# A change to a kernel

A Trainium2 kernel in Tile. Each change is traced through the code before it is run; then its result is given, and at the end why.

## The inputs

From the reference program:

~~~python
kernel_name = 'mk_gps_d1_gnn_r8_0d03de'
~~~

The reference program's inputs, by name, type and shape:

~~~text
x: float32 [6250, 256]
src: int32 [100000]
dst: int32 [100000]
L0_gnn_W1: float32 [256, 256]
L0_gnn_b1: float32 [256]
L0_gnn_W2: float32 [256, 256]
L0_gnn_b2: float32 [256]
L0_mix_kln_weight: float32 [8, 1, 32]
L0_mix_kln_bias: float32 [8, 1, 32]
L0_mix_vln_weight: float32 [8, 1, 32]
L0_mix_vln_bias: float32 [8, 1, 32]
L0_ffn_gate_w: float32 [256, 8]
L0_ffn_gate_b: float32 [8]
L0_ffn_w1: float32 [8, 256, 1024]
L0_ffn_b1: float32 [8, 1024]
L0_ffn_w2: float32 [8, 1024, 256]
L0_ffn_b2: float32 [8, 256]
~~~

## The kernel

This version passes the check below. Parts that the changes do not touch are left out, as marked.

~~~python
from contextlib import ExitStack
import concourse.bass as bass
import concourse.tile as tile
from concourse import mybir
from concourse._compat import with_exitstack
F32 = mybir.dt.float32
BF16 = mybir.dt.bfloat16
I32 = mybir.dt.int32
AF = mybir.ActivationFunctionType
OP = mybir.AluOpType
AX = mybir.AxisListType
ET = mybir.EngineType
P = 128
N = 6250
D = 256
NT = 49
LAST = N - (NT - 1) * P
G = 7
NG = NT // G
DZ = 3 * D
DW = DZ + 2
E_N = 100000
KTOP = 1 << 30
SR, SG = 98, 8
SW = SG * P
REM = E_N - (SR - 1) * SW
PSRC = 54 * P
PAD = 224.0
NB = NT
J0 = 22
JP = J0 // 2
NC = JP + 1
GT = 10
GE = GT * P
NW = NB * NC
SRT = (SR + 2) * SW
NSC = (E_N + P - 1) // P
AW = D + 1
RW = 2 * D + 2
NOV = (NT + 1) * P
H, HC = 8, 32
NE, F = 8, 1024
FC = F // P
CAP = 977
SLOTS = NE * CAP
CT = (CAP + P - 1) // P
CLAST = CAP - (CT - 1) * P
EPS = 1e-5
NZ = 19
NM = 8
NR = 2
FMAX = 3.4028234663852886e38
def rows(t):
    return P if t < NT - 1 else LAST
@with_exitstack
def gnn_mix_moe_kernel(ctx: ExitStack, tc: tile.TileContext, x, src, dst, w1t, b1g, w2t, b2g,
                       kw, kb, vw, vb, gate_w, gate_b, fw1, fb1, fw2, fb2, out):
    nc = tc.nc
    dram = ctx.enter_context(tc.tile_pool(name="dram", bufs=1, space=bass.MemoryType.DRAM))
    z_d = dram.tile([NT * P, DZ], BF16, name="z_d")
    srt_d = dram.tile([SRT], I32, name="srt_d")
    st_d = dram.tile([64 * NC, 1], I32, name="st_d")
    ovf_d = dram.tile([NOV, AW], F32, name="ovf_d")
    buf_d = dram.tile([SLOTS + NT * P, RW], F32, name="buf_d")
    const = ctx.enter_context(tc.tile_pool(name="const", bufs=1))
    jp = const.tile([P, P], I32, name="jp")
    nc.gpsimd.iota(jp, pattern=[[1, P]], base=0, channel_multiplier=-1)
    ident = const.tile([P, P], F32, name="ident")
    nc.vector.tensor_scalar(ident, jp, 0.0, None, op0=OP.is_equal)
    before = const.tile([P, P], BF16, name="before")
    nc.vector.tensor_scalar(before, jp, 0.0, None, op0=OP.is_gt)
    minus = const.tile([P, P], BF16, name="minus")
    nc.vector.tensor_scalar(minus, ident, -1.0, None, op0=OP.mult)
    ones_b = const.tile([P, P], BF16, name="ones_b")
    nc.vector.memset(ones_b, 1.0)
    ones_f = const.tile([P, P], F32, name="ones_f")
    nc.vector.memset(ones_f, 1.0)
    iot = const.tile([P, 2 * P], I32, name="iot")
    nc.gpsimd.iota(iot, pattern=[[1, 2 * P]], base=0, channel_multiplier=0)
    lane = const.tile([P, P], F32, name="lane")
    nc.vector.tensor_copy(lane, iot[:, :P])
    rev = const.tile([P, NE], F32, name="rev")
    nc.vector.tensor_scalar(rev, iot[:, :NE], -1.0, float(NE), op0=OP.mult, op1=OP.add)
    tok_i = const.tile([P, NT], I32, name="tok_i")
    nc.gpsimd.iota(tok_i, pattern=[[P, NT]], base=SLOTS, channel_multiplier=1)
    tok = const.tile([P, NT], F32, name="tok")
    nc.vector.tensor_copy(tok, tok_i)
    num = const.tile([P, NT], F32, name="num")
    nc.vector.tensor_scalar(num, tok, -float(SLOTS), None, op0=OP.add)
    eps = const.tile([P, 1], F32, name="eps")
    nc.vector.memset(eps, EPS)
    mv1 = const.tile([P, NT, 2], F32, name="mv1")
    rs1 = const.tile([P, NT], F32, name="rs1")
    nm1 = const.tile([P, NT], F32, name="nm1")
    st_r = const.tile([1, NW], I32, name="st_r")
    nscan = const.tile([1, 1], I32, name="nscan")
    gw = const.tile([P, 2, NE], F32, name="gw")
    gb = const.tile([P, NE], F32, name="gb")
    fb1_s = const.tile([P, NE * FC], F32, name="fb1_s")
    wc = const.tile([P, 2, D], F32, name="wc")
    bias = const.tile([P, D], F32, name="bias")
    kwc = const.tile([P, 2], F32, name="kwc")
    kbc = const.tile([P, 2], F32, name="kbc")
    vwr = const.tile([P, D], F32, name="vwr")
    vbr = const.tile([P, D], F32, name="vbr")
    wgt_p = ctx.enter_context(tc.tile_pool(name="wgt", bufs=2))
    zs_ = ExitStack()
    z_p = zs_.enter_context(tc.tile_pool(name="z", bufs=1))
    z_s = z_p.tile([P, J0, DW], BF16, name="z_s")
    def load_x(t, t0, n):
        full = n if t0 + n < NT else n - 1
        if full < n:
            nc.vector.memset(t[:, n - 1, :], 0.0)
        if full:
            nc.sync.dma_start(t[:, :full, :],
                              x[t0 * P:(t0 + full) * P, :].rearrange("(t p) d -> p t d", p=P))
        if full < n:
            nc.sync.dma_start(t[:LAST, n - 1, :], x[(NT - 1) * P:, :])
    with tc.tile_pool(name="early", bufs=1) as ep, tc.tile_pool(name="work", bufs=2) as wp, \
            tc.tile_pool(name="eps", bufs=1, space=bass.MemoryType.PSUM) as pp:
        s_i = ep.tile([SR, SW], I32, name="s_i")
        d_i = ep.tile([SR, SW], I32, name="d_i")
        for t, a, v, eng in ((s_i, src, PSRC, nc.sync), (d_i, dst, 0, nc.scalar)):
            nc.vector.memset(t[96:SR, REM:], v)
            eng.dma_start(t[:96, :], a[:96 * SW].rearrange("(r w) -> r w", w=SW))
            eng.dma_start(t[96:97, :], a[None, 96 * SW:97 * SW])
            eng.dma_start(t[97:98, :REM], a[None, 97 * SW:])
        w2s = ep.tile([P, 2, D], F32, name="w2s")
# ... lines 129 to 131 left out
        bias2 = ep.tile([P, D], F32, name="bias2")
# ... lines 133 to 141 left out
        zero = ep.tile([P, RW], F32, name="zero")
        nc.gpsimd.memset(zero, 0.0)
        nc.gpsimd.memset(zero[:, RW - 1:], float(NT * P))
        nz = SLOTS // P
        nc.scalar.dma_start(buf_d[:nz * P, :].rearrange("(t p) d -> p t d", p=P),
                            zero[:, None, :].to_broadcast([P, nz, RW]))
        nc.scalar.dma_start(buf_d[nz * P:SLOTS, :], zero[:SLOTS - nz * P, :])
        nc.scalar.dma_start(ovf_d.rearrange("(t p) d -> p t d", p=P),
                            zero[:, None, :AW].to_broadcast([P, NT + 1, AW]))
        padk = ep.tile([2, SW], F32, name="padk")
        nc.gpsimd.memset(padk, PAD)
        nc.scalar.dma_start(srt_d[SR * SW:].rearrange("(r w) -> r w", w=SW), padk.bitcast(I32))
        nc.gpsimd.memset(z_s[:, :, DZ:], 1.0)
        kx = ep.tile([SR, SW], F32, name="kx")
        ky = ep.tile([SR, SW], F32, name="ky")
        kxi, kyi = kx.bitcast(I32), ky.bitcast(I32)
        nc.vector.tensor_scalar(kyi, s_i, 7, 20, op0=OP.logical_shift_right, op1=OP.logical_shift_left)
        nc.vector.tensor_scalar(kxi, d_i, 7, KTOP, op0=OP.logical_shift_left, op1=OP.bitwise_or)
        nc.vector.tensor_tensor(kxi, kxi, kyi, op=OP.bitwise_or)
# ... lines 161 to 163 left out
        HS = SW // 2
        halves = (slice(0, HS), slice(HS, SW))
        def pairs(a, b, j, mirror=False):
            a = a.rearrange("r (m q) -> r m q", q=2 * j)
            b = b.rearrange("r (m q) -> r m q", q=2 * j)
            lo, hi = a[:, :, :j], a[:, :, j:]
            if mirror:
                hi = hi[:, :, ::-1]
            nc.vector.tensor_tensor(b[:, :, :j], lo, hi, op=OP.min)
            nc.vector.tensor_tensor(b[:, :, j:], lo, hi, op=OP.max)
        def step(j, mirror=False):
            nonlocal cur, oth
            pairs(cur, oth, j, mirror)
            cur, oth = oth, cur
        def last_steps():
            nonlocal cur, oth
            for hf in halves:
                a, b = cur, oth
                for j in (4, 2, 1):
                    pairs(a[:, hf], b[:, hf], j)
                    a, b = b, a
            cur, oth = oth, cur
        for k in range(10):
            step(1 << k, True)
            for i in reversed(range(3 if k == 9 else 0, k)):
                step(1 << i)
        last_steps()
        for q in range(1, 8):
            B = 1 << q
            h = B // 2
            pn = pp.tile([P, SG, P], F32, name="pn")
            pr = pp.tile([P, SG, P], F32, name="pr")
            for k, hf in enumerate(halves):
                nc.scalar.copy(oth[:, hf], cur[:, hf][:, ::-1])
                for g in range(4 * k, 4 * k + 4):
                    nc.tensor.transpose(pn[:, g, :SR], cur[:, g * P:(g + 1) * P], ident[:SR, :SR])
                for g in range(4 * k, 4 * k + 4):
                    nc.tensor.transpose(pr[:, (g + 4) % 8, :SR], oth[:, g * P:(g + 1) * P], ident[:SR, :SR])
            c, o = (ep.tile([P, SG, SR], F32, name=f"c{i}") for i in range(2))
            low = wp.tile([P, SG, 64], F32, name="low", bufs=1)
# ... lines 204 to 206 left out
            if nb:
# ... lines 208 to 211 left out
                for b in (slice(0, SG // 2), slice(SG // 2, SG)):
                    nc.scalar.copy(l[:, b], v[:, b, :, :h])
                    nc.vector.tensor_tensor(t[:, b, :, :h], l[:, b], w[:, b, :, h:][:, :, :, ::-1], op=OP.min)
                    nc.vector.tensor_tensor(t[:, b, :, h:], l[:, b, :, ::-1], w[:, b, :, h:], op=OP.max)
            n = max(0, rem - h)
            if n:
                i0 = s + B - rem
                l = low[:, :, nb * h:nb * h + n]
                nc.scalar.copy(l, pn[:, :, i0:i0 + n])
                nc.vector.tensor_tensor(c[:, :, i0:i0 + n], l, pr[:, :, s + h:SR][:, :, ::-1], op=OP.min)
                nc.vector.tensor_tensor(c[:, :, s + h:], l[:, :, ::-1], pr[:, :, s + h:SR], op=OP.max)
                if i0 > s:
                    nc.scalar.copy(c[:, :, s:i0], pn[:, :, s:i0])
            elif rem:
                nc.scalar.copy(c[:, :, s:], pn[:, :, s:SR])
            j = h // 2
            while j:
# ... lines 229 to 231 left out
                nc.vector.tensor_tensor(w[:, :, :, :j], v[:, :, :, :j], v[:, :, :, j:], op=OP.min)
                nc.vector.tensor_tensor(w[:, :, :, j:], v[:, :, :, :j], v[:, :, :, j:], op=OP.max)
                n = max(0, SR - s - j)
                if n:
                    nc.vector.tensor_tensor(o[:, :, s:s + n], c[:, :, s:s + n], c[:, :, s + j:], op=OP.min)
                    nc.vector.tensor_tensor(o[:, :, s + j:], c[:, :, s:s + n], c[:, :, s + j:], op=OP.max)
                e = min(s + j, SR)
                if e > s + n:
                    nc.scalar.copy(o[:, :, s + n:e], c[:, :, s + n:e])
                c, o = o, c
                j //= 2
# ... lines 243 to 245 left out
            pt = pp.tile([P, SG, P], F32, name="pn")
            lo = wp.tile([SR, SG, P // 2], F32, name="lo", bufs=1)
            u = cur.rearrange("r (g p) -> r g p", p=P)
            for k in range(2):
# ... lines 250 to 253 left out
                for g in range(4 * k, 4 * k + 4):
                    nc.tensor.transpose(pt[:SR, g, :], o[:, g, :], ident)
                nc.scalar.copy(lo[:, gs], pt[:SR, gs, :P // 2])
            for k in range(2):
                gs = slice(4 * k, 4 * k + 4)
                nc.vector.tensor_tensor(u[:, gs, :P // 2], lo[:, gs], pt[:SR, gs, P // 2:], op=OP.min)
                nc.vector.tensor_tensor(u[:, gs, P // 2:], lo[:, gs], pt[:SR, gs, P // 2:], op=OP.max)
            for i in (5, 4, 3):
                step(1 << i)
            last_steps()
        for r0, r1 in ((0, 96), (96, SR)):
            nc.sync.dma_start(srt_d[r0 * SW:r1 * SW].rearrange("(r w) -> r w", w=SW), cur.bitcast(I32)[r0:r1])
        nc.vector.tensor_add(bias, bias, bias2)
        HQ = 256
        dig = [ep.tile([SR, SW], BF16, name=f"dig{i}") for i in range(2)]
# ... lines 269 to 272 left out
        ph = pp.tile([P, 2 * NB], F32, name="ph")
        HC2 = slice(0, 2 * NC)
        for i in range(SW // (2 * HQ)):
            cs = slice(i * 2 * HQ, (i + 1) * 2 * HQ)
            hot = []
            for k, n in ((0, NB), (1, NC)):
                o1 = ep.tile([SR, 2, n, HQ], BF16, name=f"o1{k}")
                v = dig[k][:, cs].rearrange("r (h i) -> r h i", i=HQ)
                for u in range(n):
                    nc.vector.tensor_scalar(o1[:, :, u, :], v, float(u), None, op0=OP.is_equal)
                hot.append(o1.rearrange("r h u i -> r (h u) i"))
            for m in range(HQ):
                nc.tensor.matmul(ph[HC2], hot[1][:, :, m], hot[0][:, :, m], start=(i == 0 and m == 0),
                                 stop=(i == SW // (2 * HQ) - 1 and m == HQ - 1))
        pi = ep.tile([P, 1], I32, name="pi")
        nc.gpsimd.iota(pi, pattern=[[0, 1]], base=0, channel_multiplier=1)
        hf = ep.tile([P, 2], F32, name="hf")
        nc.vector.tensor_scalar(hf[:, 1:], pi, float(NC), None, op0=OP.is_ge)
        nc.vector.tensor_scalar(hf[:, :1], pi, float(NC), None, op0=OP.is_lt)
        pc_ = ep.tile([P, 1], F32, name="pc_")
        nc.vector.tensor_scalar(pc_, hf[:, 1:], -float(NC), None, op0=OP.mult)
        nc.vector.tensor_tensor(pc_, pc_, pi, op=OP.add)
        cnt = ep.tile([P, NB], F32, name="cnt")
        nc.vector.tensor_scalar(cnt[HC2], ph[HC2, :NB], hf[HC2, :1], None, op0=OP.mult)
        nc.vector.scalar_tensor_tensor(cnt[HC2], ph[HC2, NB:], hf[HC2, 1:], cnt[HC2], op0=OP.mult, op1=OP.add)
        cb = [ep.tile([P, NB + 1], F32, name=f"cb{i}") for i in range(2)]
# ... lines 299 to 307 left out
        less = ep.tile([P, NC], F32, name="less")
        nc.vector.tensor_scalar(less, lane[:, :NC], pc_, None, op0=OP.is_gt)
        same = ep.tile([P, NC], F32, name="same")
        nc.vector.tensor_scalar(same, lane[:, :NC], pc_, None, op0=OP.is_equal)
        pst = pp.tile([P, NB], F32, name="ph")
        nc.tensor.matmul(pst[:NC], ones_f[HC2, :NC], cb[0][HC2, :NB], start=True, stop=False)
        nc.tensor.matmul(pst[:NC], less[HC2], cnt[HC2], start=False, stop=True)
        st_i = ep.tile([NC, NB], I32, name="st_i")
        nc.vector.tensor_copy(st_i, pst[:NC])
        with nc.allow_non_contiguous_dma("a few hundred numbers"):
            nc.sync.dma_start(st_d[:NW].rearrange("(b c) o -> c (b o)", c=NC), st_i)
        nc.sync.dma_start(st_d[NW:].rearrange("n o -> o n"), padk.bitcast(I32)[:1, :(64 - NB) * NC])
        pcn = pp.tile([P, NB], F32, name="ph")
        nc.tensor.matmul(pcn[:NC], same[HC2], cnt[HC2], start=True, stop=True)
        room = ep.tile([P, 1], F32, name="room")
        nc.vector.tensor_scalar(room, pi, float(NC - 1), float(GE - P), op0=OP.is_equal, op1=OP.mult)
        nc.vector.tensor_scalar(room, room, float(P), None, op0=OP.add)
        ovr = ep.tile([P, NB], F32, name="ovr")
        nc.vector.tensor_scalar(ovr[:NC], pcn[:NC], room[:NC], None, op0=OP.is_gt)
        ovm = ep.tile([P, 1], F32, name="ovm")
        nc.vector.tensor_reduce(ovm[:NC], ovr[:NC], AX.X, OP.max)
        pov = pp.tile([P, 1], F32, name="ph")
        nc.tensor.matmul(pov[:1], ovm[:NC], ones_f[:NC, :1], start=True, stop=True)
        nc.vector.tensor_scalar(nscan, pov[:1], 0.0, float(NSC), op0=OP.is_gt, op1=OP.mult)
        nc.sync.dma_start(st_r, st_d[:NW].rearrange("n o -> o n"))
        for g in range(NG):
            gs = slice(g * G, (g + 1) * G)
            xg = wp.tile([P, G, D], F32, name="xg")
            load_x(xg, g * G, G)
            st6 = wp.tile([P, G, 6], F32, name="st6")
# ... lines 338 to 340 left out
            nc.scalar.activation(rs1[:, gs], mv1[:, gs, 1], AF.Sqrt, bias=eps)
            nc.vector.reciprocal(rs1[:, gs], rs1[:, gs])
            nc.vector.scalar_tensor_tensor(nm1[:, gs], mv1[:, gs, 0], -1.0, rs1[:, gs], op0=OP.mult,
                                           op1=OP.mult)
            for t in range(G):
                tt = g * G + t
                zr = z_s[:, tt, :] if tt < J0 else wp.tile([P, DW], BF16, name="zr", bufs=3)
                xn = wp.tile([P, D], F32, name="xn")
                nc.scalar.activation(xn, xg[:, t, :], AF.Identity, scale=rs1[:, tt:tt + 1],
                                     bias=nm1[:, tt:tt + 1])
                pT = pp.tile([P, 2, P], F32, name="pT")
                for c in range(2):
                    nc.tensor.transpose(pT[:, c, :], xn[:, c * P:(c + 1) * P], ident)
                xT = wp.tile([P, 2, P], F32, name="xT")
                nc.scalar.copy(xT, pT)
                pz = pp.tile([P, D], F32, name="pz", bufs=2)
                for c in range(2):
                    nc.tensor.matmul(pz, xT[:, c, :], w2s[:, c, :], start=(c == 0), stop=(c == 1))
                for k in range(3):
                    nc.scalar.copy(zr[:, k * D:(k + 1) * D], pz)
                    if k < 2:
                        nc.tensor.matmul(pz, minus, zr[:, k * D:(k + 1) * D], start=False, stop=True,
                                         skip_group_check=True)
                nc.sync.dma_start(z_d[tt * P:(tt + 1) * P, :], zr[:, :DZ])
    def add_rows(ps, lhsT, z, first, last):
        nc.tensor.matmul(ps[:, :AW], lhsT, z[:, 2 * D:DZ + 1], start=first, stop=False, skip_group_check=True)
        nc.tensor.matmul(ps[:, :D], lhsT, z[:, D:2 * D], start=False, stop=False, skip_group_check=True)
        nc.tensor.matmul(ps[:, :D], lhsT, z[:, :D], start=False, stop=last, skip_group_check=True)
    nit = nc.values_load(nscan[0:1, 0:1], min_val=0, max_val=NSC,
                         skip_runtime_bounds_check_because="zero or NSC by its arithmetic")
    with tc.tile_pool(name="over", bufs=1) as op, \
            tc.tile_pool(name="ops", bufs=1, space=bass.MemoryType.PSUM) as pp:
        own = op.tile([P, 1], I32, name="own")
        nc.gpsimd.iota(own, pattern=[[0, 1]], base=NT * P, channel_multiplier=1)
        ownf = op.tile([P, 1], F32, name="ownf")
        nc.vector.tensor_copy(ownf, own)
        rank = op.tile([P, 1], F32, name="rank")
        nc.vector.tensor_scalar(rank, ownf, -float(NT * P), None, op0=OP.add)
        with tc.For_i(0, nit) as i:
            key = op.tile([P, 1], I32, name="key")
            nc.sync.dma_start(key, srt_d[bass.ds(i * P, P)].rearrange("(p o) -> p o", o=1))
            ngb = op.tile([P, 1], I32, name="ngb")
            nc.vector.tensor_scalar(ngb, key, 7, (1 << 13) - 1, op0=OP.logical_shift_right, op1=OP.bitwise_and)
            bk = op.tile([P, 1], I32, name="bk")
            nc.vector.tensor_scalar(bk, key, 20, 63, op0=OP.logical_shift_right, op1=OP.bitwise_and)
            sr = op.tile([P, 1], I32, name="sr")
            nc.vector.tensor_scalar(sr, key, P - 1, None, op0=OP.bitwise_and)
            nc.vector.scalar_tensor_tensor(sr, bk, float(P), sr, op0=OP.mult, op1=OP.add)
            cl = op.tile([P, 1], I32, name="cl")
            nc.vector.tensor_scalar(cl, ngb, 8, None, op0=OP.logical_shift_right)
            cf = op.tile([P, 1], F32, name="cf")
            nc.vector.tensor_scalar(cf, cl, float(NC - 1), None, op0=OP.min)
            room = op.tile([P, 1], F32, name="room")
# ... lines 394 to 396 left out
            first = op.tile([P, 1], I32, name="first")
            nc.gpsimd.indirect_dma_start(out=first, out_offset=None, in_=st_d,
                                         in_offset=bass.IndirectOffsetOnAxis(ap=cl, axis=0))
            nc.vector.tensor_tensor(room, room, first, op=OP.add)
            on = op.tile([P, 1], F32, name="on")
            nc.vector.tensor_tensor(on, room, rank, op=OP.is_le)
            real = op.tile([P, 1], F32, name="real")
            nc.vector.tensor_scalar(real, sr, float(NT * P), None, op0=OP.is_lt)
            nc.vector.tensor_mul(on, on, real)
            tf = op.tile([P, 1], F32, name="tf")
# ... lines 407 to 409 left out
            ti = op.tile([P, 1], I32, name="ti")
            nc.vector.tensor_copy(ti, tf)
            wide = op.tile([P, P], F32, name="wide")
            nc.vector.tensor_scalar(wide, ones_f, tf, None, op0=OP.mult)
            pw = pp.tile([P, P], F32, name="pw")
            nc.tensor.transpose(pw, wide, ident)
            eqo = op.tile([P, P], BF16, name="eqo")
            nc.vector.tensor_scalar(eqo, pw, tf, None, op0=OP.is_equal)
            zo = op.tile([P, DW], BF16, name="zo")
            nc.vector.memset(zo[:, DZ:], 1.0)
            nc.gpsimd.indirect_dma_start(out=zo[:, :DZ], out_offset=None, in_=z_d,
                                         in_offset=bass.IndirectOffsetOnAxis(ap=ngb, axis=0))
            po = pp.tile([P, AW], F32, name="po")
            add_rows(po, eqo, zo, True, True)
            so = op.tile([P, AW], F32, name="so")
            nc.gpsimd.indirect_dma_start(out=so, out_offset=None, in_=ovf_d,
                                         in_offset=bass.IndirectOffsetOnAxis(ap=ti, axis=0))
            nc.vector.tensor_add(so, so, po)
            nc.gpsimd.indirect_dma_start(out=ovf_d, out_offset=bass.IndirectOffsetOnAxis(ap=ti, axis=0),
                                         in_=so, in_offset=None)
            nc.vector.tensor_scalar(rank, rank, float(P), None, op0=OP.add)
    def expert_weights(e):
        w1e = wgt_p.tile([P, 2, F], F32, name="w1e")
        nc.scalar.dma_start(w1e, fw1[e].rearrange("(c p) f -> p c f", p=P))
        w2e = wgt_p.tile([P, FC, D], F32, name="w2e")
        nc.scalar.dma_start(w2e, fw2[e].rearrange("(c p) d -> p c d", p=P))
        b2e = wgt_p.tile([P, D], F32, name="b2e")
        nc.scalar.dma_start(b2e, fb2[e:e + 1, :].to_broadcast([P, D]))
        return w1e, w2e, b2e
    with tc.tile_pool(name="gather", bufs=1) as ap_, tc.tile_pool(name="gwork", bufs=2) as wp, \
            tc.tile_pool(name="gps", bufs=1, space=bass.MemoryType.PSUM) as pp:
        lane_p = pp.tile([P, 2 * P], F32, name="lane_p")
        nc.vector.tensor_copy(lane_p, iot)
        base = ap_.tile([P, NW], I32, name="base")
        nc.gpsimd.iota(base, pattern=[[32, NB], [1, NC]], base=0, channel_multiplier=0)
        nc.vector.tensor_scalar(base, base, 15, KTOP, op0=OP.logical_shift_left, op1=OP.bitwise_or)
        def edges(b0, nb):
            kg = ap_.tile([P, G, GT], I32, name="kg", bufs=2)
            kc = ap_.tile([G * NC, P], I32, name="kc", bufs=2)
            for b in range(nb):
# ... lines 450 to 452 left out
                for c in range(NC):
                    nc.sync.dma_start(kc[b * NC + c:b * NC + c + 1, :], srt_d[None, bass.ds(offs[c], P)])
                nc.sync.dma_start(kg[:, b, :],
                                  srt_d[bass.ds(offs[JP], GE)].rearrange("(p t) -> p t", t=GT))
            pk = pp.tile([P, G * NC], F32, name="pc", bufs=2)
            n = nb * NC
            nc.tensor.transpose(pk[:, :n], kc.bitcast(F32)[:n], ident[:n, :n])
            ci = ap_.tile([P, G * NC], I32, name="ci", bufs=2)
            nvl = ap_.tile([P, G * NC], F32, name="nvl", bufs=2)
            sll = ap_.tile([P, G * NC], F32, name="sll", bufs=2)
# ... lines 463 to 468 left out
            idx = ap_.tile([P, G, GT], I32, name="idx", bufs=2)
            nc.vector.tensor_scalar(idx[:, :nb], kg[:, :nb], 7, (1 << 13) - 1, op0=OP.logical_shift_right,
                                    op1=OP.bitwise_and)
            sn = ap_.tile([P, G, GT], I32, name="sn", bufs=2)
# ... lines 473 to 476 left out
            lf = ap_.tile([P, G, GT], F32, name="lf", bufs=2)
            for b in range(nb):
                nc.vector.tensor_scalar(lf[:, b, :], sn[:, b, :], -float((b0 + b) * P + (KTOP >> 13)), None,
                                        op0=OP.add)
            return [(idx[:, b, :], lf[:, b, :, None], nvl[:, b * NC:b * NC + JP, None],
                     sll[:, b * NC:b * NC + JP, None]) for b in range(nb)]
        batches = [(0, 1), (1, 2), (3, 4)] + [(g * G, G) for g in range(1, NG)]
        at_hand = []
        def bucket_edges(b):
            if not at_hand:
                at_hand.extend(edges(*batches.pop(0)))
            mine = at_hand.pop(0)
            if not at_hand and batches:
                at_hand.extend(edges(*batches.pop(0)))
            return mine
        zb = []
        for i in range(NZ):
            zt = ap_.tile([P, DW], BF16, name=f"zb{i}")
            nc.gpsimd.memset(zt[:, DZ:], 1.0)
            zb.append(zt)
        def bucket(b):
            ov = wp.tile([P, AW], F32, name="ov")
            nc.sync.dma_start(ov, ovf_d[b * P:(b + 1) * P, :])
            idx, lf, nvl, sll = bucket_edges(b)
            on = wp.tile([P, JP, 2 * P], BF16, name="on")
            nc.vector.tensor_tensor(on, lane_p[:, None, :].to_broadcast([P, JP, 2 * P]),
                                    nvl.to_broadcast([P, JP, 2 * P]), op=OP.is_equal)
            od = wp.tile([P, JP, P], BF16, name="od")
            nc.vector.tensor_tensor(od, lane_p[:, None, :P].to_broadcast([P, JP, P]),
                                    sll.to_broadcast([P, JP, P]), op=OP.is_equal)
            og = wp.tile([P, GT, P], BF16, name="og")
            nc.vector.tensor_tensor(og, lane_p[:, None, :P].to_broadcast([P, GT, P]),
                                    lf.to_broadcast([P, GT, P]), op=OP.is_equal)
            pa = pp.tile([P, AW], F32, name="pa", bufs=2)
            def counts(j0):
                n = min(4, J0 - j0)
                pc = pp.tile([P, 4, P], F32, name="pc", bufs=2)
                for j in range(j0, j0 + n):
                    nc.tensor.matmul(pc[:, j - j0, :], on[:, j // 2, (j % 2) * P:(j % 2 + 1) * P],
                                     od[:, j // 2, :], start=True, stop=True, skip_group_check=True)
                cn = wp.tile([P, 4, P], BF16, name="cn", bufs=3)
                nc.scalar.copy(cn[:, :n, :], pc[:, :n, :])
                return cn
            ahead_c = counts(0)
            for j0 in range(0, J0, 4):
                cn = ahead_c
                if j0 + 4 < J0:
                    ahead_c = counts(j0 + 4)
                for j in range(j0, min(j0 + 4, J0)):
                    add_rows(pa, cn[:, j - j0, :], z_s[:, j, :], j == 0, False)
            for t in range(GT):
                zt = zb[(b * GT + t) % NZ]
                nc.gpsimd.indirect_dma_start(
                    out=zt[:, :DZ], out_offset=None, in_=z_d,
                    in_offset=bass.IndirectOffsetOnAxis(ap=idx[:, t:t + 1], axis=0))
                add_rows(pa, og[:, t, :], zt, False, t == GT - 1)
            nc.vector.tensor_add(ov, ov, pa)
            rc = wp.tile([P, 1], F32, name="rc", bufs=4)
            nc.vector.tensor_scalar(rc, ov[:, D:], 1.0, None, op0=OP.max)
            nc.vector.reciprocal(rc, rc)
            mean = ap_.tile([P, D], F32, name="mean", bufs=NM)
            nc.scalar.activation(mean, ov[:, :D], AF.Copy, scale=rc)
            return mean
        def norm1(o, xt, tt):
            nc.scalar.activation(o, xt, AF.Identity, scale=rs1[:, tt:tt + 1], bias=nm1[:, tt:tt + 1])
        first_means = []
        with tc.tile_pool(name="mix", bufs=1) as mp, \
                tc.tile_pool(name="mps", bufs=1, space=bass.MemoryType.PSUM) as mpp:
            pS = [mpp.tile([P, P + 1], F32, name=f"pS{c}") for c in range(2)]
            for g in range(NG):
                xg = mp.tile([P, G, D], F32, name="xg")
                load_x(xg, g * G, G)
                u = mp.tile([P, G * 2, P + 1], F32, name="u")
                nc.gpsimd.memset(u[:, :, P:], 1.0)
                for t in range(G):
                    norm1(u[:, 2 * t:2 * t + 2, :P], xg[:, t, :].rearrange("p (c k) -> p c k", c=2), g * G + t)
                uh = u[:, :, :P].rearrange("p k (h e) -> p k h e", e=HC)
                hs = [P, G * 2, P // HC]
                m = wp.tile(hs, F32, name="m")
# ... lines 556 to 560 left out
                sd = wp.tile(hs, F32, name="sd")
# ... lines 562 to 566 left out
                for k in range(2 * G):
                    nc.tensor.matmul(pS[k % 2], u[:, k, :P], u[:, k, :], start=(g == 0 and k < 2),
                                     stop=(g == NG - 1 and k >= 2 * G - 2))
                if g < NM - 1:
                    first_means.append(bucket(g))
            for c in range(2):
                cs = slice(c * P, (c + 1) * P)
                kwc1, kbc1 = kwc[:, c:c + 1], kbc[:, c:c + 1]
                su = mp.tile([P, P], F32, name="su")
                nc.vector.tensor_scalar(su, ones_f, pS[c][:, P:P + 1], None, op0=OP.mult)
                psr = mpp.tile([P, P], F32, name="psr")
                nc.tensor.matmul(psr, su, ident, start=True, stop=True)
                a = mp.tile([P, P], F32, name=f"a{c}")
                nc.vector.tensor_scalar(a, psr, kbc1, None, op0=OP.mult)
                nc.vector.scalar_tensor_tensor(a, pS[c][:, :P], kwc1, a, op0=OP.mult, op1=OP.add)
                nc.vector.tensor_mul(a, a, vwr[:, cs])
                k1 = mp.tile([P, 2], F32, name=f"k1{c}")
# ... lines 584 to 586 left out
                nc.vector.scalar_tensor_tensor(a, vbr[:, cs], k1[:, 1:2], a, op0=OP.mult, op1=OP.add)
                for h in range(4):
                    r = slice(h * HC, (h + 1) * HC)
                    w = wc[r, c, c * P + h * HC:c * P + (h + 1) * HC]
                    nc.vector.scalar_tensor_tensor(w, a[r, r], 1.0 / N, w, op0=OP.mult, op1=OP.add)
                nc.vector.tensor_add(wc[:, c, cs], wc[:, c, cs], ident)
        ahead = [expert_weights(e) for e in range(2)]
        ebase = ap_.tile([P, NT + 1, NE], F32, name="ebase")
        nc.vector.memset(ebase[:, 0, :], 0.0)
        with tc.tile_pool(name="lps", bufs=1, space=bass.MemoryType.PSUM) as lp:
            for g in range(NG):
                gs = slice(g * G, (g + 1) * G)
                st6 = wp.tile([P, G, 6], F32, name="st6")
                mv = wp.tile([P, G, 2], F32, name="mv")
                row = wp.tile([P, G, RW], F32, name="row", bufs=NR)
                hn = row[:, :, :D]
                for t in range(G):
                    tt = g * G + t
                    mean = first_means.pop(0) if first_means else bucket(tt)
                    xt = row[:, t, D:2 * D]
                    load_x(row[:, t:t + 1, D:2 * D], tt, 1)
                    xn = wp.tile([P, D], F32, name="xn")
                    norm1(xn, xt, tt)
                    pT = lp.tile([P, 2, P], F32, name="pT")
                    for c in range(2):
                        nc.tensor.transpose(pT[:, c, :], xn[:, c * P:(c + 1) * P], ident)
                    xT = wp.tile([P, 2, P], F32, name="xT")
                    nc.scalar.copy(xT, pT)
                    py = lp.tile([P, D], F32, name="py")
                    for c in range(2):
                        nc.tensor.matmul(py, xT[:, c, :], wc[:, c, :], start=(c == 0), stop=(c == 1))
                    nc.vector.tensor_add(xt, xt, bias)
                    nc.vector.tensor_add(xt, xt, py)
# ... lines 620 to 622 left out
                rs = wp.tile([P, G], F32, name="rs")
                nc.scalar.activation(rs, mv[:, :, 1], AF.Sqrt, bias=eps)
                nc.vector.reciprocal(rs, rs)
                lgr = lp.tile([P, 3, G * NE], F32, name="lgr")
                lgp = lgr[:, 0, :].rearrange("p (t e) -> p t e", e=NE)
                rkp = lgr[:, 1:, :]
                for t in range(G):
                    nc.vector.tensor_scalar(hn[:, t, :], row[:, t, D:2 * D], mv[:, t, 0:1], rs[:, t:t + 1],
                                            op0=OP.subtract, op1=OP.mult)
                    pT = lp.tile([P, 2, P], F32, name="pT")
                    for c in range(2):
                        nc.tensor.transpose(pT[:, c, :], hn[:, t, c * P:(c + 1) * P], ident)
                    hT = wp.tile([P, 2, P], F32, name="hT")
                    nc.scalar.copy(hT, pT)
                    for c in range(2):
                        nc.tensor.matmul(lgp[:, t, :], hT[:, c, :], gw[:, c, :], start=(c == 0), stop=(c == 1),
                                         skip_group_check=True)
                shape = [P, G, NE]
                lg = wp.tile(shape, F32, name="lg")
                nc.vector.tensor_add(lg, lgp, gb[:, None, :].to_broadcast(shape))
                mx = wp.tile([P, G], F32, name="mx")
                nc.vector.tensor_reduce(mx, lg, AX.X, OP.max)
                mxb = mx[:, :, None].to_broadcast(shape)
                eq = wp.tile(shape, F32, name="eq")
                nc.vector.tensor_tensor(eq, lg, mxb, op=OP.is_equal)
                nc.vector.tensor_mul(eq, eq, rev[:, None, :].to_broadcast(shape))
                sel = wp.tile([P, G], F32, name="sel")
                nc.vector.tensor_reduce(sel, eq, AX.X, OP.max)
                oh = wp.tile(shape, BF16, name="ohe")
                nc.vector.tensor_tensor(oh, rev[:, None, :].to_broadcast(shape),
# ... lines 653 to 655 left out
                prb = wp.tile([P, G], F32, name="prb")
                nc.vector.tensor_reduce(prb, lg, AX.X, OP.add)
                nc.vector.reciprocal(prb, prb)
                oh2 = oh.rearrange("p t e -> p (t e)")
                nc.tensor.matmul(rkp[:, 0, :], before, oh2, start=True, stop=True,
                                 skip_group_check=True)
                nc.tensor.matmul(rkp[:, 1, :], ones_b, oh2, start=True, stop=True,
                                 skip_group_check=True)
                for t in range(G):
                    tt = g * G + t
                    nc.vector.tensor_add(ebase[:, tt + 1, :], ebase[:, tt, :], rkp[:, 1, t * NE:(t + 1) * NE])
                pv = wp.tile(shape, F32, name="pv")
                nc.vector.tensor_add(pv, rkp[:, 0, :].rearrange("p (t e) -> p t e", e=NE), ebase[:, gs, :])
                nc.vector.tensor_mul(pv, pv, oh)
                pos = wp.tile([P, G], F32, name="pose")
                nc.vector.tensor_reduce(pos, pv, AX.X, OP.add)
                kept = wp.tile([P, G], F32, name="kept")
# ... lines 673 to 675 left out
                first = wp.tile([P, G], F32, name="first")
                nc.vector.tensor_scalar(first, sel, -float(CAP), float(NE * CAP), op0=OP.mult, op1=OP.add)
                sl = wp.tile([P, G], F32, name="sl")
                nc.vector.scalar_tensor_tensor(sl, pos, float(CAP - 1), first, op0=OP.min, op1=OP.add)
                nc.vector.tensor_sub(sl, sl, tok[:, gs])
                nc.vector.tensor_mul(sl, sl, kept)
                slot_s = wp.tile([P, G], I32, name="slot_s")
                nc.vector.tensor_add(slot_s, sl, tok[:, gs])
                full = G if g < NG - 1 else G - 1
                r0 = g * G * P
                nc.sync.dma_start(out[r0:r0 + full * P, :].rearrange("(t p) d -> p t d", p=P),
                                  row[:, :full, D:2 * D])
                if full < G:
                    nc.sync.dma_start(out[(NT - 1) * P:, :], row[:LAST, G - 1, D:2 * D])
                for t in range(G):
                    r = rows(g * G + t)
# ... lines 692 to 697 left out
    with tc.tile_pool(name="ffn", bufs=2) as wp, \
            tc.tile_pool(name="fps", bufs=1, space=bass.MemoryType.PSUM) as pp:
        for e in range(NE):
            w1e, w2e, b2e = ahead.pop(0)
            bt = wp.tile([P, CT, RW], F32, name="bt")
# ... lines 703 to 706 left out
            bT = wp.tile([P, 2, CAP], F32, name="bT")
            for t in range(CT):
                n = P if t < CT - 1 else CLAST
                pT = pp.tile([P, 2, P], F32, name="pT", bufs=2)
# ... lines 711 to 713 left out
            hm = wp.tile([P, FC, CAP], F32, name="hm")
            half = (CAP + 1) // 2
            for f in range(FC):
                for c0, c1 in ((0, half), (half, CAP)):
                    pu = pp.tile([P, half], F32, name="pu", bufs=3)
# ... lines 719 to 723 left out
            tki = wp.tile([P, CT], I32, name="tki")
            nc.vector.tensor_copy(tki[:, :CT - 1], bt[:, :CT - 1, RW - 1])
            nc.vector.tensor_copy(tki[:CLAST, CT - 1:], bt[:CLAST, CT - 1:, RW - 1])
            for t in range(CT):
                n = P if t < CT - 1 else CLAST
                pd = pp.tile([P, D], F32, name="pd", bufs=2)
# ... lines 730 to 732 left out
                yt = wp.tile([P, D], F32, name="yt", bufs=3)
                nc.vector.tensor_add(yt[:n], pd[:n], b2e[:n])
                nc.vector.tensor_scalar(yt[:n], yt[:n], bt[:n, t, RW - 2:RW - 1], None, op0=OP.mult)
                lim = wp.tile([P, D], F32, name="lim", bufs=3)
                low = wp.tile([P, D], F32, name="low")
                ok = wp.tile([P, D], I32, name="ok")
# ... lines 739 to 751 left out
_IN = [
# ... lines 753 to 761 left out
_LAY = {
# ... lines 763 to 767 left out
def kernel(**inputs):
# ... lines 769 to 773 left out
    for name, given, lay in _IN:
        a = _np.ascontiguousarray(_LAY[lay](_np.asarray(inputs[given])))
        arrays[f"in_{name}_dram"] = a
        args[name] = nc.dram_tensor(f"in_{name}_dram", a.shape, mybir.dt.from_np(a.dtype),
                                    kind="ExternalInput").ap()
    out = nc.dram_tensor("out_dram", (N, D), F32, kind="ExternalOutput").ap()
# ... lines 780 to 784 left out
~~~

## The check

Each version is built for the chip and then run in the instruction-level simulator with its race detector on. The run must end, and the outputs must be finite and agree with the reference within bounds. A version can fail by a data race, a semaphore race, a deadlock, NaN or inf, wrong values, a read of memory that it has not written, or a refusal by the build. The simulator fills memory that was never written with NaN and refuses most reads of bytes that still belong to an earlier tile. Tile gives a tile its slot at its first write; tiles of one tag take their slots in the order in which the code first writes them, while other ready work may be reordered; a deadlock over slots is found when the kernel is built.

## Change 1, to the kernel above

~~~diff
--- before.py
+++ after.py
@@ -5,6 +5,7 @@
 from concourse._compat import with_exitstack
 F32 = mybir.dt.float32
 BF16 = mybir.dt.bfloat16
+F32R = mybir.dt.float32r
 I32 = mybir.dt.int32
 AF = mybir.ActivationFunctionType
 OP = mybir.AluOpType
@@ -17,7 +18,7 @@
 LAST = N - (NT - 1) * P
 G = 7
 NG = NT // G
-DZ = 3 * D
+DZ = 2 * D
 DW = DZ + 2
 E_N = 100000
 KTOP = 1 << 30
@@ -27,15 +28,15 @@
 PSRC = 54 * P
 PAD = 224.0
 NB = NT
-J0 = 22
+J0 = 24
 JP = J0 // 2
 NC = JP + 1
-GT = 10
+GT = 9
 GE = GT * P
 NW = NB * NC
 SRT = (SR + 2) * SW
 NSC = (E_N + P - 1) // P
-AW = D + 1
+AW = D + 2
 RW = 2 * D + 2
 NOV = (NT + 1) * P
 H, HC = 8, 32
@@ -46,7 +47,7 @@
 CT = (CAP + P - 1) // P
 CLAST = CAP - (CT - 1) * P
 EPS = 1e-5
-NZ = 19
+NZ = 14
 NM = 8
 NR = 2
 FMAX = 3.4028234663852886e38
@@ -57,7 +58,7 @@
                        kw, kb, vw, vb, gate_w, gate_b, fw1, fb1, fw2, fb2, out):
     nc = tc.nc
     dram = ctx.enter_context(tc.tile_pool(name="dram", bufs=1, space=bass.MemoryType.DRAM))
-    z_d = dram.tile([NT * P, DZ], BF16, name="z_d")
+    z_d = dram.tile([NT * P, DZ], F32R, name="z_d")
     srt_d = dram.tile([SRT], I32, name="srt_d")
     st_d = dram.tile([64 * NC, 1], I32, name="st_d")
     ovf_d = dram.tile([NOV, AW], F32, name="ovf_d")
@@ -69,7 +70,7 @@
     nc.vector.tensor_scalar(ident, jp, 0.0, None, op0=OP.is_equal)
     before = const.tile([P, P], BF16, name="before")
     nc.vector.tensor_scalar(before, jp, 0.0, None, op0=OP.is_gt)
-    minus = const.tile([P, P], BF16, name="minus")
+    minus = const.tile([P, P], F32R, name="minus")
     nc.vector.tensor_scalar(minus, ident, -1.0, None, op0=OP.mult)
     ones_b = const.tile([P, P], BF16, name="ones_b")
     nc.vector.memset(ones_b, 1.0)
@@ -106,7 +107,7 @@
     wgt_p = ctx.enter_context(tc.tile_pool(name="wgt", bufs=2))
     zs_ = ExitStack()
     z_p = zs_.enter_context(tc.tile_pool(name="z", bufs=1))
-    z_s = z_p.tile([P, J0, DW], BF16, name="z_s")
+    z_s = z_p.tile([P, J0, DW], F32R, name="z_s")
     def load_x(t, t0, n):
         full = n if t0 + n < NT else n - 1
         if full < n:
@@ -344,7 +345,7 @@
                                            op1=OP.mult)
             for t in range(G):
                 tt = g * G + t
-                zr = z_s[:, tt, :] if tt < J0 else wp.tile([P, DW], BF16, name="zr", bufs=3)
+                zr = z_s[:, tt, :] if tt < J0 else wp.tile([P, DW], F32R, name="zr", bufs=3)
                 xn = wp.tile([P, D], F32, name="xn")
                 nc.scalar.activation(xn, xg[:, t, :], AF.Identity, scale=rs1[:, tt:tt + 1],
                                      bias=nm1[:, tt:tt + 1])
@@ -356,15 +357,12 @@
                 pz = pp.tile([P, D], F32, name="pz", bufs=2)
                 for c in range(2):
                     nc.tensor.matmul(pz, xT[:, c, :], w2s[:, c, :], start=(c == 0), stop=(c == 1))
-                for k in range(3):
-                    nc.scalar.copy(zr[:, k * D:(k + 1) * D], pz)
-                    if k < 2:
-                        nc.tensor.matmul(pz, minus, zr[:, k * D:(k + 1) * D], start=False, stop=True,
-                                         skip_group_check=True)
+                nc.scalar.copy(zr[:, :D], pz)
+                nc.tensor.matmul(pz, minus, zr[:, :D], start=False, stop=True, skip_group_check=True)
+                nc.scalar.copy(zr[:, D:DZ], pz)
                 nc.sync.dma_start(z_d[tt * P:(tt + 1) * P, :], zr[:, :DZ])
     def add_rows(ps, lhsT, z, first, last):
-        nc.tensor.matmul(ps[:, :AW], lhsT, z[:, 2 * D:DZ + 1], start=first, stop=False, skip_group_check=True)
-        nc.tensor.matmul(ps[:, :D], lhsT, z[:, D:2 * D], start=False, stop=False, skip_group_check=True)
+        nc.tensor.matmul(ps[:, :AW], lhsT, z[:, D:], start=first, stop=False, skip_group_check=True)
         nc.tensor.matmul(ps[:, :D], lhsT, z[:, :D], start=False, stop=last, skip_group_check=True)
     nit = nc.values_load(nscan[0:1, 0:1], min_val=0, max_val=NSC,
                          skip_runtime_bounds_check_because="zero or NSC by its arithmetic")
@@ -413,9 +411,9 @@
             nc.vector.tensor_scalar(wide, ones_f, tf, None, op0=OP.mult)
             pw = pp.tile([P, P], F32, name="pw")
             nc.tensor.transpose(pw, wide, ident)
-            eqo = op.tile([P, P], BF16, name="eqo")
+            eqo = op.tile([P, P], F32R, name="eqo")
             nc.vector.tensor_scalar(eqo, pw, tf, None, op0=OP.is_equal)
-            zo = op.tile([P, DW], BF16, name="zo")
+            zo = op.tile([P, DW], F32R, name="zo")
             nc.vector.memset(zo[:, DZ:], 1.0)
             nc.gpsimd.indirect_dma_start(out=zo[:, :DZ], out_offset=None, in_=z_d,
                                          in_offset=bass.IndirectOffsetOnAxis(ap=ngb, axis=0))
@@ -491,7 +489,7 @@
             return mine
         zb = []
         for i in range(NZ):
-            zt = ap_.tile([P, DW], BF16, name=f"zb{i}")
+            zt = ap_.tile([P, DW], F32R, name=f"zb{i}")
             nc.gpsimd.memset(zt[:, DZ:], 1.0)
             zb.append(zt)
         def bucket(b):
@@ -504,7 +502,7 @@
             od = wp.tile([P, JP, P], BF16, name="od")
             nc.vector.tensor_tensor(od, lane_p[:, None, :P].to_broadcast([P, JP, P]),
                                     sll.to_broadcast([P, JP, P]), op=OP.is_equal)
-            og = wp.tile([P, GT, P], BF16, name="og")
+            og = wp.tile([P, GT, P], F32R, name="og")
             nc.vector.tensor_tensor(og, lane_p[:, None, :P].to_broadcast([P, GT, P]),
                                     lf.to_broadcast([P, GT, P]), op=OP.is_equal)
             pa = pp.tile([P, AW], F32, name="pa", bufs=2)
@@ -514,7 +512,7 @@
                 for j in range(j0, j0 + n):
                     nc.tensor.matmul(pc[:, j - j0, :], on[:, j // 2, (j % 2) * P:(j % 2 + 1) * P],
                                      od[:, j // 2, :], start=True, stop=True, skip_group_check=True)
-                cn = wp.tile([P, 4, P], BF16, name="cn", bufs=3)
+                cn = wp.tile([P, 4, P], F32R, name="cn", bufs=3)
                 nc.scalar.copy(cn[:, :n, :], pc[:, :n, :])
                 return cn
             ahead_c = counts(0)
@@ -532,7 +530,7 @@
                 add_rows(pa, og[:, t, :], zt, False, t == GT - 1)
             nc.vector.tensor_add(ov, ov, pa)
             rc = wp.tile([P, 1], F32, name="rc", bufs=4)
-            nc.vector.tensor_scalar(rc, ov[:, D:], 1.0, None, op0=OP.max)
+            nc.vector.tensor_scalar(rc, ov[:, D:D + 1], 1.0, None, op0=OP.max)
             nc.vector.reciprocal(rc, rc)
             mean = ap_.tile([P, D], F32, name="mean", bufs=NM)
             nc.scalar.activation(mean, ov[:, :D], AF.Copy, scale=rc)
~~~

### Trace

1. Hunks in order.
   - `F32R = mybir.dt.float32r` is a new name.
   - `DZ` goes 768 to 512, so `DW` goes 770 to 514.
   - `J0` 22 to 24, `JP` 11 to 12, `NC` 12 to 13, `NW` 588 to 637, `GT` 10 to 9, `GE` 1280 to 1152, `AW` 257 to 258.
   - `NZ` 19 to 14.
   - `z_d` (DRAM), `minus`, `z_s`, `zr`, `eqo`, `zo`, `zb{i}`, `og` and `cn` go BF16 to F32R.
   - The three-way split of `pz` becomes a two-way split.
   - `add_rows` goes from three matmuls to two.
   - `rc` reads `ov[:, D:D + 1]`.

2. Shapes in `add_rows`. `z[:, D:]` on a 514-wide row is columns 256..513, 258 wide, and `ps[:, :AW]` is 258 wide. They match. Columns 512 and 513 are the ones: `memset(z_s[:, :, DZ:], 1.0)`, `memset(zo[:, DZ:], 1.0)` and `memset(zt[:, DZ:], 1.0)` each write two columns. The previously unread second ones column now has a writer before its first read. `pa` is 1032 bytes, within one 2 KiB bank.

3. Accumulation in `pa`. For j=0, `start=True` covers columns 0..257, then the second matmul adds to columns 0..255. For j=12 and j=23 both have `start=False`. The last is t=8, `t == GT - 1`, with `stop=True`. Each of the 258 columns gets its bit from the first matmul, so nothing in the chain adds to stale data. This closes.

4. The split. `copy(zr[:, :D], pz)` writes the high part, `minus` times it is added into `pz`, and the remainder goes to `zr[:, D:DZ]`. `pz` keeps its bits from the group that started with `c == 0`, so the second matmul adds. RAW and WAR are tracked by Tile. `add_rows` sums columns D..2D and 0..D, the two parts. Numerically the pair carries more than one rounded part. This closes.

5. Counting by 13 columns. `HC2 = slice(0, 26)`, `ph` is `[P, 98]`, and `hot[1]` gives 2*13=26 columns. `kc` has `G * NC` = 91 partitions, at most 128. `st_d` has 64*13=832 rows, and `st_d[NW:]` has 195 = (64-49)*13 entries, matching `padk[:1, :195]`. The base pattern steps 32 per bucket with 13 in use. Sources below 24*128 = 3072 = 12*256 take the counted path and the rest go to column 12. This is consistent.

6. Does the smaller `GE` lose edges? A 128-node bucket holds about 2048 edges, and about 0.508 of them lie above source 3072, near 1041 with deviation about 32. 1152 is some 3.4 deviations away. A bucket over it sets `ovr` through `room` (128 + 1152 - 128 in row 12) and runs the scan with `nit = NSC`. The scan's `room` lines and the lines inside `edges` are left out. No fault is shown.

7. `ov[:, D:]` would now be two wide, and the change narrows it to `ov[:, D:D + 1]` for a `[P, 1]` `rc`. Both ovf columns are zeroed by `zero[:, None, :AW]`, where `RW` is 514 and its odd last value sits at column 513, beyond 257. This closes.

8. New operand legality, DMA. The line is `nc.sync.dma_start(z_d[tt * P:(tt + 1) * P, :], zr[:, :DZ])`, and both sides are now float32r. Is this a plain copy? The Trainium skill, "DMA: Bandwidth & Descriptors", says that a float32r source is read as float32, so a float32r destination always counts as a cast. It says that cast during DMA belongs to the GpSimd queue alone, and that this is enforced at build time. `nc.sync` is HWDGE. No `bitcast` stands on either side of this line. At tt=0, `zr = z_s[:, 0, :]` is F32R and `z_d` is F32R, so the first trip already issues a casting DMA on SP. The suspicion stands. The build would refuse this instruction on its first trace.

9. The indirect loads `zt[:, :DZ] <- z_d` and `zo[:, :DZ] <- z_d` also have float32r destinations, but they are issued from GpSimd, where a cast is allowed. They do not fail by that rule.

10. Matmul operands. `cn`, `og`, `eqo` and `minus` are F32R against F32R moving data, so no pair mixes BF16 with a 4-byte type. `pc` still uses BF16 `on` and `od`. The Trainium skill does not say how a memset of float32r is treated.

11. Space with `gather` open, in bytes per partition, each tile rounded to 32.
   - `const`: 13824.
   - `wgt`: 2*(8192+8192+1024) = 34816.
   - `z_s`: 24*514*4 = 49344.
   - `ap_`: base 2560; kg, idx, sn and lf 2048; kc 1024; ci, nvl and sll 2304; zb 14*2080 = 29120; mean 8192; ebase 1600. Together 46848.
   - `wp` bucket tiles: ov 2112, on 12288, od 6144, og 9216, cn 6144, rc 128. Together 36032.
   - `wp` remainder: row 28800; xn, xT and hT 6144; small tiles about 3584. Together about 38528.

    The total is about 219392. Usable space after the descriptor scratch is about 208 KiB = 212992 by the Trainium skill, "SBUF — State Buffer". The excess is about 6400 before any hidden tile. The same sum with the old constants is about 195264, which fits. `z_s` is read by `bucket` up to the last group, so it cannot be gone by then. This is a second refusal of the same kind, less firm because of rounding and the "about" in the limit.

12. Ordering. The removed copies and matmuls carried only waits generated by Tile. The `zb` ring of 14 over 9 gathers per bucket reuses a tile only after tracked reads by `add_rows`. No race or slot cycle is seen.

13. Weighing. Arithmetic, shapes and indices hold. The sync-queue DMA into a float32r destination is certain and met while tracing the early phase. The SBUF overflow comes later. Both are refusals by the build, before any value is computed. The forecast is a build refusal.

Verdict before the run: the build refuses it (chance of passing: 5 in 100).

### Result

The version was refused by the build.

~~~text
AssertionError: memset: ap has dtype dt.float32r, which MEMSET cannot write (the compiler back end fails NEFF generation with NCC_IXCG864, an ISA check); memset a float32 bitcast of the access pattern instead, ap.bitcast(dt.float32), which fills it with the constant's float32 bits (a float32r matmul truncates the low 12 mantissa bits of whatever the tile holds)
  line 779, in kernel: gnn_mix_moe_kernel(tc, out=out, **args)
  line 155, in gnn_mix_moe_kernel: nc.gpsimd.memset(z_s[:, :, DZ:], 1.0)
~~~

## Trying a fix

The message says that MEMSET cannot write dt.float32r and stops at `nc.gpsimd.memset(z_s[:, :, DZ:], 1.0)`, its line 155. Change 1 turned `z_s` from BF16 to F32R and left this memset of columns 512 and 513 as it was. `zt` and `zo` got the same new type, and their memsets carry the same slip. A memset in the repair must write the bits of 1.0 through a float32 view; 1.0 has no low mantissa bits to lose, so the counts stay exact. The float32r matmul operands remain, as the change wants. The store of `zr[:, :DZ]` into `z_d` on `nc.sync` is the same kind of slip: by step 8 a float32r destination makes it a cast, which that queue cannot do. Float32 views on both sides make it a plain copy of values already written as float32r.

~~~diff
--- before.py
+++ after.py
@@ -153,5 +153,5 @@
         nc.gpsimd.memset(padk, PAD)
         nc.scalar.dma_start(srt_d[SR * SW:].rearrange("(r w) -> r w", w=SW), padk.bitcast(I32))
-        nc.gpsimd.memset(z_s[:, :, DZ:], 1.0)
+        nc.gpsimd.memset(z_s[:, :, DZ:].bitcast(F32), 1.0)
         kx = ep.tile([SR, SW], F32, name="kx")
         ky = ep.tile([SR, SW], F32, name="ky")
@@ -361,5 +361,5 @@
                 nc.tensor.matmul(pz, minus, zr[:, :D], start=False, stop=True, skip_group_check=True)
                 nc.scalar.copy(zr[:, D:DZ], pz)
-                nc.sync.dma_start(z_d[tt * P:(tt + 1) * P, :], zr[:, :DZ])
+                nc.sync.dma_start(z_d[tt * P:(tt + 1) * P, :].bitcast(F32), zr[:, :DZ].bitcast(F32))
     def add_rows(ps, lhsT, z, first, last):
         nc.tensor.matmul(ps[:, :AW], lhsT, z[:, D:], start=first, stop=False, skip_group_check=True)
@@ -415,5 +415,5 @@
             nc.vector.tensor_scalar(eqo, pw, tf, None, op0=OP.is_equal)
             zo = op.tile([P, DW], F32R, name="zo")
-            nc.vector.memset(zo[:, DZ:], 1.0)
+            nc.vector.memset(zo[:, DZ:].bitcast(F32), 1.0)
             nc.gpsimd.indirect_dma_start(out=zo[:, :DZ], out_offset=None, in_=z_d,
                                          in_offset=bass.IndirectOffsetOnAxis(ap=ngb, axis=0))
@@ -491,5 +491,5 @@
         for i in range(NZ):
             zt = ap_.tile([P, DW], F32R, name=f"zb{i}")
-            nc.gpsimd.memset(zt[:, DZ:], 1.0)
+            nc.gpsimd.memset(zt[:, DZ:].bitcast(F32), 1.0)
             zb.append(zt)
         def bucket(b):
~~~

All three memsets of float32r tiles now write float32 views, and the SP store moves float32 to float32, so neither rule is broken. The patch adds no tile and no byte. The gathers into `zt` and `zo` stay on GpSimd, where a cast is allowed. The heavy risk is space: step 11 counts 219392 bytes against 212992, and the `mix` pool may stand on top of that. A refusal over space is more likely than a pass. Chance of passing: 27 in 100.

The patched version was refused by the build.

~~~text
ValueError: Not enough space for pool "work" with 28.46875 kb per partition, max_allocated=0 in MemoryType.SB. There was 13.625 kb per partition left
  Pool allocated at kernel.py:120
  line 779, in kernel: gnn_mix_moe_kernel(tc, out=out, **args)
~~~

### A second try, on top of the first

The run shows no memset refusal any more; the space fault that the first one hid now shows. Pool `work` asks for 28.46875 kb: `xg` 14336, `xn` and `xT` 4096, `zr` 6240, `low` and `lo` 4096, `st6` 384, together 29152 bytes. Only 13.625 kb, 13952 bytes, are left, so 15200 are short. The change widened `z_s` by 15456, `zr` by 1536, `o11` by 1024 and `const` by 448. With `HQ` at 128, `o10` and `o11` halve, which frees 31744. The gather phase grew by 24064 (`const` 448, `z_s` 15456, bucket tiles 8704, `gather` less by 544), and `mix` stands on top. One `row` buffer frees 14400, four fewer `zb` tiles 8320 and one `cn` buffer 2048, together 24768. Buffers shrink here, so the new split and its constants for edges stay.

~~~diff
--- before.py
+++ after.py
@@ -48,7 +48,7 @@
 CLAST = CAP - (CT - 1) * P
 EPS = 1e-5
-NZ = 14
+NZ = 10
 NM = 8
-NR = 2
+NR = 1
 FMAX = 3.4028234663852886e38
 def rows(t):
@@ -266,5 +266,5 @@
             nc.sync.dma_start(srt_d[r0 * SW:r1 * SW].rearrange("(r w) -> r w", w=SW), cur.bitcast(I32)[r0:r1])
         nc.vector.tensor_add(bias, bias, bias2)
-        HQ = 256
+        HQ = 128
         dig = [ep.tile([SR, SW], BF16, name=f"dig{i}") for i in range(2)]
         nc.vector.tensor_scalar(s_i, s_i, 7, None, op0=OP.logical_shift_right)
@@ -513,5 +513,5 @@
                     nc.tensor.matmul(pc[:, j - j0, :], on[:, j // 2, (j % 2) * P:(j % 2 + 1) * P],
                                      od[:, j // 2, :], start=True, stop=True, skip_group_check=True)
-                cn = wp.tile([P, 4, P], F32R, name="cn", bufs=3)
+                cn = wp.tile([P, 4, P], F32R, name="cn", bufs=2)
                 nc.scalar.copy(cn[:, :n, :], pc[:, :n, :])
                 return cn
~~~

The early phase gains 31744 bytes against 15200 missing. By printed tiles the gather phase ends 704 below the version that passed; left-out tiles sized by `NC` could take part of that. The `HQ` loop runs four times over the same 1024 columns, with its start and stop following. Two `cn` tiles suffice for one batch ahead, and `row` carries nothing between groups, so no slot cycle is expected. Left-out lines and float32r accuracy remain the risks. Chance of passing: 66 in 100.

The patched version passed the check.

The run confirms that the memset repair and the space cuts together satisfy the check; the patched version was not run on a chip. Only the `HQ` cut answers a printed space message. No run tested the smaller `NZ`, `NR` and `cn`, or the float32 views on the `z_d` store, alone. The patch cures the fault for the check but gives up buffers of `row`, `zb` and `cn`.

## Why change 1 failed

The deciding rule of the first refusal comes from the message: MEMSET does not write float32r. In the kernel before change 1 the three fills were protected by the tiles' type, `BF16`.

The second fault is space in SBUF. A pool is given room for all its tags and buffers at once, on top of the pools that are still open, and the build refuses a pool that does not fit. Before the change the narrower `z_s` and `zr` left that room. The shortage itself comes from the second message. The refusal falls on the early `work` pool, before the gather phase that step 11 summed.

On a chip. The build refuses this version, so no program exists and nothing reaches a chip.

The trace in hindsight. The outcome was reached by a wrong first cause. Step 8 decided it, on the sync-queue DMA into a float32r `z_d`.

- Step 13: "certain and met while tracing the early phase" does not make that DMA first; the `z_s` memset is traced earlier. "The SBUF overflow comes later" names the wrong phase too: once the memsets were mended, the early pool `work` was refused.
- Step 2: "each write two columns" is false, since MEMSET writes none of these F32R patterns.
- Step 11: the total of 219392 stands for the pools it lists, with estimated small tiles, but it leaves out the `mix` pool, which is open above them.

Step 10 left the float32r memset open, and the result settles it as refused. The suspicion of a space excess in step 11 was sound in kind, though no run measured the gather phase with the buffers of change 1. Step 8 rests on the cast rule of a skill page; the float32r DMA was not run by itself, as the first try already gave it float32 views. Step 6 leaned on left-out scan lines.

To carry over. When a change retypes tiles to float32r, check every instruction that writes them, memsets of constant columns first, in the order the code traces them; per the message a memset needs a float32 bitcast of the access pattern. Then sum the space of every phase in which the wider tiles are open, the early one included.
